# A change to a kernel

A Trainium2 kernel in raw Bass. Each change is traced through the code before it is run; then its result is given, and at the end why.

## The inputs

From the reference program:

~~~python
kernel_name = 'mk_decoder_preln_d1_seqx_r4_5aa9d0'
~~~

The reference program's inputs, by name, type and shape:

~~~text
x: float32 [8, 100, 256]
ctx_1024: float32 [8, 361, 256]
L0_attn_Wq: float32 [256, 256]
L0_attn_bq: float32 [256]
L0_attn_Wk: float32 [256, 256]
L0_attn_bk: float32 [256]
L0_attn_Wv: float32 [256, 256]
L0_attn_bv: float32 [256]
L0_attn_Wo: float32 [256, 256]
L0_attn_bo: float32 [256]
L0_attn_token_positions: int32 [512]
L0_xattn_W: float32 [256, 256]
L0_xattn_b: float32 [256]
L0_ffn_Wg: float32 [256, 8]
L0_ffn_W1: float32 [8, 256, 512]
L0_ffn_W2: float32 [8, 512, 256]
~~~

## The kernel

This version passes the check below. Parts that the changes do not touch are left out, as marked.

~~~python
import concourse.bass as bass
from concourse import mybir
from concourse.alu_op_type import AluOpType as ALU
from contextlib import ExitStack
B, S, D = 8, 100, 256
H, DK = 16, 16
M = 361
E, F = 8, 512
KC = D // 128
FC = F // 128
MC = [128, 128, M - 256]
CAP = B * S // E
EPS = 1e-5
QKW = 2 * D
# ... lines 15 to 20 stand in the diff
ROUNDS = (CAP + 7) // 8
SLOT = 128
NT = (B * S + E * (SLOT - 1)) // SLOT
CODED = 5
HOME = 2 * KC * F
NL = (B * S + SLOT - 1) // SLOT
R16 = 0
RA, RB = 64, 72
RSP = 80
RTOT, RLOW = 144, 208
RCW = 272
def decoder_layer(nc, x, ctx_t, ctx_n, wqkv_t, wo_t, biases, bv_cols, rope, w_x, b_x, wg, w1, w2,
                  router_const, tie_order, before, steps, out):
    fp32, bf16, fp16 = mybir.dt.float32, mybir.dt.bfloat16, mybir.dt.float16
    ACT = mybir.ActivationFunctionType
    AX = mybir.AxisListType
    stack = ExitStack()
    with stack:
        def sb(name, shape, dt=fp32):
            return stack.enter_context(nc.sbuf_tensor(name, shape, dt))
        def pb(name, shape):
            return stack.enter_context(nc.psum_tensor(name, shape, fp32))
        def sem(name):
            return stack.enter_context(nc.semaphore(name))
# ... lines 45 to 62 left out
        idf = sb("idf", [128, 128])
        rc = sb("rc", [64, RCW])
        bef_sb = sb("bef_sb", [S, 2 * S + B + SLOT])
        bef = bef_sb[:, 0:2 * S].rearrange("p (k s) -> p k s", k=2)
        stp = sb("stp", [S, NL + NT])
# ... lines 68 to 118 left out
        lg = sb("lg", [S, B, E])
        lmax = sb("lmax", [S, B])
        lgm = sb("lgm", [S, B, E])
        lge = sb("lge", [S, B, E])
        lsum = sb("lsum", [S, B])
        lrec = sb("lrec", [S, B])
        prob = sb("prob", [S, E, B])
        pTr = sb("pTr", [64, S])
        half = pT[:].rearrange("p h s -> p (h s)")[0:40, 0:4 * S]
        top = sb("top", [40, 8 * ROUNDS])
        joined = sb("joined", [8, CAP])
        thr8 = sb("thr8", [8, 1])
# ... lines 131 to 138 stand in the diff
            "p (e f) b -> p e f b", e=E) for i in (1, 2, 3))
        fours = pl[:, 4:6].rearrange("p h s -> p (h s)").rearrange("p (e f b) -> p e f b", e=E, b=B)
        twos = pl[:, 6:7].rearrange("p h s -> p (h s)").rearrange("p (e f b) -> p e f b", e=E, b=B)
        befb = pl[:, 1:3].rearrange("p h s -> p (h s)")[:, 0:2 * S].bitcast(bf16).rearrange("p (k s) -> p k s", k=2)
        def by_e(at, n=E):
            return t2[:, at:at + n * B].rearrange("p (e b) -> p e b", b=B)
        place_of, key, msk = by_e(0), by_e(64), by_e(128)
        chosen, chosen4, chosen2 = by_e(192), by_e(256, 4), by_e(288, 2)
        best = sb("best", [S, B])
        gate_of = sb("wmax", [S, B])
        hot = t2[:, 304:336].bitcast(bf16).rearrange("p (e b) -> p e b", e=E)
        upto, place, mine = t2[:, 336:345], by_e(352), by_e(416)
        tiles_of, mine_sum = t2[:, 480:489], t2[:, 496:504]
        load_e = sb("load_e", [S, E])
# ... lines 153 to 158 stand in the diff
        in_tile = qk[:, 168:168 + B * NT].rearrange("p (b t) -> p b t", b=B)
        who = sb("who", [S, B, NT], fp16)
        gate_parts = sb("gate_parts", [S, B, 3], bf16)
        gate_rest = [sb(f"gate_rest{n}", [S, B]) for n in range(2)]
        gate_in = qk[:, 0:B * 3 * NT // 2].bitcast(bf16).rearrange("p (b n t) -> p b n t", b=B, n=3)
        row_out = sb("row_out", [SLOT, NT], int32)
        row_in = sb("row_in", [SLOT, NT], int32)
        gate = sb("gate", [SLOT, NT])
        past = qk[0:1, 280:280 + NT * E].rearrange("p (t e) -> p t e", t=NT)
        eidf = sb("eidf", [1, NT])
        code = [sb(f"code{n}", [1, NT - CODED + 1]) for n in range(CODED - 2)]
        codes = sb("codes", [1, NT - CODED + 1], mybir.dt.int32)
# ... lines 171 to 185 left out
        rows = [old_ctx_n[:, t * DX:(t + 1) * DX] for t in range(NT)]
        z3 = [old_ctx_n[:, NT * DX + t * D:NT * DX + (t + 1) * D] for t in range(2)]
        table = nc.dram_tensor("table", (B * S, DX), fp32)[:]
        out_rows = out.rearrange("b s d -> (b s) d")
        pair = [pb(f"pair{i}", [128, 2, 512]) for i in range(4)]
        bank = [pair[i // 2][:, i % 2, :] for i in range(8)]
        ld = {n: sem("ld_" + n) for n in
              ("x0", "x", "wqkv", "rope", "bias", "wo", "wx", "ctx0", "ctx1", "ctx2", "ctx3", "rc")}
# ... lines 194 to 212 left out
        ph_made_a, ph_made_b = sem("ph_made_a"), sem("ph_made_b")
        pl_made = [sem("pl_made_a"), sem("pl_made_b")]
        av_made = [sem("av_made_a"), sem("av_made_b")]
        rec_made, o_ready = sem("rec_made"), sem("o_ready")
        oT_made, oT_kept = sem("oT_made"), sem("oT_kept")
        y_made, x1_ready = sem("y_made"), sem("x1_ready")
        z2_ready, z2T_made, z2T_kept = sem("z2_ready"), sem("z2T_made"), sem("z2T_kept")
        g_made, g_kept, c_kept = sem("g_made"), sem("g_kept"), sem("c_kept")
        a_made, mx_step, nb_ready = sem("a_made"), sem("mx_step"), sem("nb_ready")
        p2_ready, p2T_made, p2T_kept = sem("p2_ready"), sem("p2T_made"), sem("p2T_kept")
        r2_made, al_made, x2_ready = sem("r2_made"), sem("al_made"), sem("x2_ready")
# ... lines 224 to 230 stand in the diff
            sem(n) for n in ("prob_ready", "probT_kept", "top_ready", "thr8_ready", "counts_ready", "sel_ready"))
        hot_ready, ranks_made = sem("hot_ready"), sem("ranks_made")
        key_ready, gate_step, parts_ready = sem("key_ready"), sem("gate_step"), sem("parts_ready")
        lanes_made = sem("lanes_made")
        lane_ready, gates_ready = sem("lane_ready"), sem("gates_ready")
        rows_made, gates_made, rows_ready = sem("rows_made"), sem("gates_made"), sem("rows_ready")
        gathered = [sem(f"gathered{t}") for t in range(NT)]
        out_done = sem("out_done")
        xT_made, xh_made, xl_made = sem("xT_made"), sem("xh_made"), sem("xl_made")
        h_made, h_kept, hh_made, hl_made = sem("h_made"), sem("h_kept"), sem("hh_made"), sem("hl_made")
        turn_made = [sem(f"turn_made{n}") for n in range(TURNS)]
# ... lines 242 to 251 left out
        def tile_pipeline(step):
            for i in range(NT + LAG2):
                step(*[i - lag if 0 <= i - lag < NT else None for lag in (0, 1, LAG2)])
# ... lines 255 to 257 left out
        def half_of(a):
            return slice(8 * a, 8 * a + 8)
# ... lines 260 to 263 left out
        def _(sp):
# ... lines 265 to 283 left out
            def context_loaded(n):
                some = slice(2 * n, 2 * n + 2)
# ... lines 286 to 290 left out
            def constants_loaded():
                sp.dma_start(rc[:], router_const).then_inc(ld["rc"], 16)
                sp.dma_start(tie[:], tie_order.partition_broadcast(S)).then_inc(ld["rc"], 16)
                sp.dma_start(bef_sb[:], before).then_inc(ld["rc"], 16)
                sp.dma_start(stp[:], steps.partition_broadcast(S)).then_inc(ld["rc"], 16)
# ... lines 296 to 305 left out
            def rows_stored(b):
                sp.wait_ge(x2_ready, b + 1)
                sp.wait_ge(rstd_made[2], b + 1)
                sp.dma_start(table[b * S:(b + 1) * S, :], xs_rows[:, b, :]).then_inc(x2_stored, 16)
# ... lines 310 to 321 left out
            for t in range(NT):
# ... lines 323 to 330 left out
        def angles(n):
            return rope_sb[:, n].unsqueeze(2).to_broadcast([S, 2, H, DK])
# ... lines 333 to 335 left out
        def _(pool):
            nc.gpsimd.memset(eps[:], EPS).then_inc(pool_set, 1)
            nc.gpsimd.memset(mhalf[:], -0.5).then_inc(pool_set, 1)
            nc.gpsimd.memset(idf[:], 1.0).then_inc(mask_step, 1)
# ... lines 340 to 342 left out
            nc.gpsimd.affine_select(idf[:], idf[:], [[-1, 128]], ALU.is_equal, 0.0, base=0, channel_multiplier=1
# ... lines 344 to 373 left out
            def deviation(k, b, done):
# ... lines 375 to 380 left out
                nc.gpsimd.tensor_scalar(nmr[k][:], mv[k][:, 0:1], rstd[k][:], -1.0, ALU.mult, ALU.mult
# ... lines 382 to 386 left out
            def deviation3(b):
# ... lines 388 to 393 left out
                nc.gpsimd.tensor_scalar(xs_rows[:, b, D:D + 1], mv[2][:, 0:1], xs_rows[:, b, D + 1:D + 2], -1.0, ALU.mult,
                                        ALU.mult).then_inc(rstd_made[2], 1)
# ... lines 396 to 412 left out
            def pool_constants():
                pool.wait_ge(mask_step, 3)
                nc.gpsimd.affine_select(idm[0:S], idm[0:S], [[-1, 128]], ALU.is_equal, 0.0, base=0,
                                        channel_multiplier=1).then_inc(masks_made, 1)
                nc.gpsimd.affine_select(causb[:], causb[:], [[0, 4], [-1, S]], ALU.is_ge, -1e9, base=0,
                                        channel_multiplier=1).then_inc(masks_made, 1)
            def pool_fillers():
# ... lines 420 to 423 left out
                for c in range(KC):
                    nc.gpsimd.tensor_copy(bxw[:, c], bx[:, c:c + 1].to_broadcast([128, S])).then_inc(pool_set, 1)
                for c in range(KC):
                    nc.gpsimd.tensor_copy(bvw[:, c], bv[:, c:c + 1].to_broadcast([128, S])).then_inc(pool_set, 1)
                nc.gpsimd.memset(mrow[0:S], 0.0).then_inc(mask_step, 1)
                pool.wait_ge(mask_step, 4)
                nc.gpsimd.affine_select(mrow[0:S], mrow[0:S], [[0, H], [1, S]], ALU.is_ge, -1e9, base=0,
# ... lines 431 to 448 left out
                    pool_fillers()
            attentions(step)
            pool.wait_ge(ld["rc"], 64)
            pool.wait_ge(lg_kept, B)
            nc.gpsimd.tensor_copy(lanes, bef_sb[:, 2 * S + B:]).then_inc(lane_ready, 1)
            nc.gpsimd.tensor_copy(befb, bef).then_inc(lane_ready, 1)
            for e in range(E):
                last = nc.gpsimd.memset(upper[:, e, 0:e + 1], 0.0)
                if e < E - 1:
                    nc.gpsimd.memset(upper[:, e, e + 1:], 1.0)
# ... lines 459 to 465 stand in the diff
            pool.wait_ge(gate_step, 3)
            nc.gpsimd.tensor_add(fours, apart_by[:, :, 0:4], apart_by[:, :, 4:8]).then_inc(gate_step, 1)
            pool.wait_ge(gate_step, 4)
            nc.gpsimd.tensor_add(twos, fours[:, :, 0:2], fours[:, :, 2:4]).then_inc(gate_step, 1)
            pool.wait_ge(gate_step, 5)
# ... lines 471 to 476 stand in the diff
            nc.gpsimd.tensor_add(chosen4, chosen[:, 0:4], chosen[:, 4:8]).then_inc(gate_step, 1)
            pool.wait_ge(gate_step, 8)
            nc.gpsimd.tensor_add(chosen2, chosen4[:, 0:2], chosen4[:, 2:4]).then_inc(gate_step, 1)
            pool.wait_ge(gate_step, 9)
            nc.gpsimd.tensor_add(gate_of[:], chosen2[:, 0], chosen2[:, 1]).then_inc(gate_step, 1)
            pool.wait_ge(rows_ready, 1)
            nc.gpsimd.tensor_tensor(who[:], in_tile[:], bef_sb[:, 2 * S:2 * S + B].unsqueeze(2).to_broadcast([S, B, NT]),
                                    ALU.mult).then_inc(lane_ready, 1)
            left = gate_of
            pool.wait_ge(gate_step, 10)
            for n in range(3):
                nc.gpsimd.tensor_copy(gate_parts[:, :, n], left[:]).then_inc(gate_step if n < 2 else parts_ready, 1)
                if n < 2:
                    pool.wait_ge(gate_step, 2 * n + 11)
# ... lines 491 to 497 stand in the diff
                                             ).then_inc(gathered[t], 16)
            for t in range(GATHERS):
                rows_gathered(t)
            for t in range(NT):
                if t + GATHERS < NT:
                    rows_gathered(t + GATHERS)
                pool.wait_ge(out_ready, t + 1)
                nc.gpsimd.indirect_dma_start(out_rows, bass.IndirectOffsetOnAxis(row_out[:, t:t + 1], 0),
                                             rows[t][:, 0:D], None,
                                             bounds_check=B * S - 1, oob_is_err=False).then_inc(out_done, 16)
            pool.wait_ge(out_done, 16 * NT)
        @block.scalar
        def _(act):
            act.wait_ge(ident_made, 1)
            nc.scalar.copy(idh[:], idf[0:S, 0:S]).then_inc(masks_cast, 1)
# ... lines 513 to 529 left out
            def high(b, k, read):
                act.wait_ge(qk_ready, 2 * b + k + 1)
                at_least(act, read, b)
                nc.scalar.copy(st[:, k, :, 0:2 + k:1 + k, :],
                               qk[:, k * D:(k + 1) * D].rearrange("p (h o d) -> p h o d", h=H, o=1
                                                                  ).to_broadcast([S, H, 2, DK])).then_inc(hi_ready[k], 1)
# ... lines 536 to 555 left out
            def exp_a(b):
                act.wait_ge(s2_made[0], b + 1)
                at_least(act, pl_made[0], b)
                nc.scalar.activation(in_pairs(pT, 0), columns(pair[1]), ACT.Exp)
            def exp_high_a(b):
                at_least(act, av_made[0], b)
                nc.scalar.activation(in_pairs(ph, 0), columns(pair[1]), ACT.Exp).then_inc(ph_made_a, 1)
            def exp_b(b):
                act.wait_ge(s2_made[1], b + 1)
                at_least(act, pl_made[1], b)
                nc.scalar.activation(in_pairs(pT, 1), columns(pair[2]), ACT.Exp)
            def exp_high_b(b):
                at_least(act, av_made[1], b)
                nc.scalar.activation(in_pairs(ph, 1), columns(pair[2]), ACT.Exp).then_inc(ph_made_b, 1)
# ... lines 570 to 580 left out
                if b == 0:
                    act.wait_ge(m_kept, 2)
                for c in range(KC):
                    nc.scalar.activation(gT[:, c], bank[4][:, c * S:(c + 1) * S], ACT.Identity,
                                         bias=wb[:, c:c + 1]).then_inc(g_kept, 1)
            def exp2(b):
                act.wait_ge(nb_ready, b + 1)
                at_least(act, p2T_made, b)
                at_least(act, r2_made, b)
                nc.scalar.activation(p2[:], bank[6][0:S, 0:M], ACT.Exp, bias=nb[:], accum_out=l2[:]).then_inc(p2_ready, 1)
            def x2T_copied(b):
# ... lines 592 to 597 stand in the diff
            def w2_high(b):
                act.wait_ge(w_in[1], 16 * (b + 1))
                nc.scalar.copy(w2h[:, b].rearrange("p k f -> p (k f)"), w2_in[:]).then_inc(w_high[1], 1)
            def step(on):
                turn(on, 6, exp2)
                turn(on, 2, v_high)
                turn(on, 2, qT_copied)
                turn(on, 4, w1_high)
                turn(on, 4, oT_copied)
                turn(on, 5, g_copied)
                turn(on, 2, kT_copied)
                turn(on, 3, exp_a)
                turn(on, 0, norm1)
                turn(on, 3, exp_high_a)
                turn(on, 1, q_high)
# ... lines 613 to 618 stand in the diff
                turn(on, 2, w2_high)
# ... lines 620 to 627 stand in the diff
            nc.scalar.copy(pTr[:], bank[0][0:64, 0:S]).then_inc(to_half, 1)
            def step(a, b, c):
                if a is not None:
                    act.wait_ge(xT_made, a + 1)
                    at_least(act, h_made, a - 1)
                    nc.scalar.copy(xh[a % 2].rearrange("p c s -> p (c s)"), bank[0][:, 0:KC * SLOT]).then_inc(xh_made, 1)
                if b is not None:
                    act.wait_ge(h_made, b + 1)
                    at_least(act, hl_made, b - 1)
                    nc.scalar.activation(h[b % 2], bank[1 + b % 2], ACT.Gelu).then_inc(h_kept, 1)
                    act.wait_ge(h_kept, b + 1)
# ... lines 639 to 643 left out
        def _(dve):
# ... lines 645 to 661 left out
            def biases_turned():
                dve.wait_ge(ld["rope"], 16)
                dve.wait_ge(ld["bias"], 16)
                nc.vector.tensor_tensor(by_heads(rb[:]), by_heads(bias[:, 0:QKW]), angles(0), ALU.mult)
                for j in range(2):
                    last = nc.vector.tensor_tensor(by_heads(rb2)[:, :, :, j::2], by_heads(bias[:, 0:QKW])[:, :, :, 1 - j::2],
                                                   angles(1)[:, :, :, j::2], ALU.mult)
                last.then_inc(rb_step, 1)
                dve.wait_ge(rb_step, 1)
                nc.vector.tensor_tensor(rb[:], rb[:], rb2, ALU.add).then_inc(rb_step, 1)
# ... lines 672 to 674 left out
            def v_low(b):
                dve.wait_ge(vh_made, b + 1)
                nc.vector.tensor_tensor(vl[:, b % 2, :, 0:DK], bank[2][0:S, 0:D].rearrange("p (h d) -> p h d", h=H),
                                        vh[:, b % 2, :, 0:DK], ALU.subtract).then_inc(vl_made, 1)
            def rope_cos(b):
# ... lines 680 to 683 left out
                nc.vector.tensor_tensor(by_heads(t1[:]), by_heads(bank[1][0:S, 0:QKW]), angles(0), ALU.mult)
            def rope_sin(b):
                q = bank[1][0:S, 0:QKW]
                for j in range(2):
                    last = nc.vector.tensor_tensor(by_heads(t2[:])[:, :, :, j::2], by_heads(q)[:, :, :, 1 - j::2],
                                                   angles(1)[:, :, :, j::2], ALU.mult)
                last.then_inc(rope_step, 1)
            def rope_sum(b):
                dve.wait_ge(rope_step, b + 1)
                nc.vector.tensor_tensor(t1[:], t1[:], t2[:], ALU.add).then_inc(rope_made, 1)
            def heads_max(b, a, held):
                dve.wait_ge(s1_made[a], b + 1)
                at_least(dve, np_ready, b)
                return nc.vector.tensor_reduce(nmax[:, half_of(a)].rearrange("p (i n) -> p i n", i=2),
                                               held[0:S, :, 0:4 * S].rearrange("p i (n s) -> p i n s", n=4),
                                               AX.X, ALU.max, negate=True)
# ... lines 700 to 714 left out
            def reciprocals(b):
                dve.wait_ge(av_made[1], b + 1)
                nc.vector.reciprocal(rec[:], bank[0][0:S, 0:H * VW].rearrange("p (n d) -> p n d", n=H)[:, :, DK]
                                     ).then_inc(rec_made, 1)
            def heads_scaled(b):
                dve.wait_ge(rec_made, b + 1)
                at_least(dve, oT_made, b)
                nc.vector.tensor_tensor(o[:].rearrange("p (n d) -> p n d", n=H),
                                        bank[0][0:S, 0:H * VW].rearrange("p (n d) -> p n d", n=H)[:, :, 0:DK],
                                        rec[:].unsqueeze(2).to_broadcast([S, H, DK]), ALU.mult).then_inc(o_ready, 1)
            def x1(b):
                dve.wait_ge(y_made, b + 1)
                dve.wait_ge(xb_ready, b + 1)
                nc.vector.tensor_tensor(xs[:, b, :], bank[0][0:S, 0:D], xs[:, b, :], ALU.add).then_inc(x1_ready, 1)
# ... lines 729 to 731 left out
            def c_of_z2(b):
                dve.wait_ge(g_made, b + 1)
                dve.wait_ge(g_kept, 2 * b + 2)
                nc.vector.tensor_tensor(cq[:], bank[4][0:S, 2 * S:2 * S + 1], bb[:], ALU.add).then_inc(c_kept, 1)
            def row_max(b):
                dve.wait_ge(a_made, b + 1)
                nc.vector.tensor_reduce(mx1[:], bank[6][0:S, 0:M], AX.X, ALU.max, negate=True).then_inc(mx_step, 1)
            def negated(b):
# ... lines 740 to 742 left out
                nc.vector.tensor_scalar(nb[:], mx1[:], cq[:], cq[:], ALU.subtract, ALU.add).then_inc(nb_ready, 1)
            def reciprocal2(b):
                dve.wait_ge(p2_ready, b + 1)
                at_least(dve, x2_ready, b)
                nc.vector.reciprocal(r2[:], l2[:]).then_inc(r2_made, 1)
            def x2(b):
                dve.wait_ge(r2_made, b + 1)
                dve.wait_ge(al_made, b + 1)
                nc.vector.scalar_tensor_tensor(xs[:, b, :], bank[1][0:S, 0:D], r2[:], xs[:, b, :],
                                               ALU.mult, ALU.add).then_inc(x2_ready, 1)
# ... lines 753 to 755 left out
            def logits_kept(b):
                dve.wait_ge(lg_made, b + 1)
                dve.wait_ge(rstd_made[2], b + 1)
                nc.vector.tensor_scalar(lg[:, b, :], bank[7][0:S, 0:E], xs_rows[:, b, D + 1:D + 2], None, ALU.mult).then_inc(lg_kept, 1)
            def m_copied():
                dve.wait_ge(m_made, 1)
                nc.vector.tensor_copy(mx[:].rearrange("p c d -> p (c d)"), bank[6]).then_inc(m_kept, 1)
            def b_copied():
                dve.wait_ge(m_made, 2)
                nc.vector.tensor_copy(wb[:], bank[5][:, 0:KC])
                nc.vector.tensor_tensor(wg_sb[:], wg_sb[:], bank[5][:, 16:16 + E].unsqueeze(1).to_broadcast([128, KC, E]),
                                        ALU.subtract)
# ... lines 768 to 773 stand in the diff
                turn(on, 4, reciprocals)
                if on(3) == 0:
                    b_copied()
                turn(on, 4, heads_scaled)
                turn(on, 2, v_low)
                turn(on, 6, reciprocal2)
                if on(2) == 0:
                    m_copied()
                turn(on, 1, rope_cos)
                turn(on, 1, rope_sin)
                turn(on, 1, rope_sum)
                turn(on, 6, p2T_copied)
                turn(on, 5, c_of_z2)
                turn(on, 4, x1)
# ... lines 788 to 793 stand in the diff
                turn(on, 5, row_max)
                turn(on, 5, negated)
# ... lines 796 to 820 stand in the diff
                link(nc.vector.max(top[:, 8 * r:8 * r + 8], left))
                if r < ROUNDS - 1:
                    link(nc.vector.match_replace(half, top[:, 8 * r:8 * r + 8], left, -1.0))
                    left = half
            nc.vector.engine_nop().then_inc(to_top, 1)
# ... lines 826 to 842 stand in the diff
            dve.wait_ge(key_ready, 1)
            link(nc.vector.scalar_tensor_tensor(msk, selv, 16.0, key, ALU.mult, ALU.add))
            link(nc.vector.tensor_reduce(best[:], by_b(msk), AX.X, ALU.max))
            nc.vector.tensor_tensor(hot, msk, over_e(best[:]), ALU.is_equal).then_inc(hot_ready, 1)
            dve.wait_ge(ranks_made, 1)
            tot, ahead = (bank[5 + k][0:S, 0:E * B].rearrange("p (e b) -> p e b", e=E) for k in range(2))
            link(nc.vector.tensor_reduce(load_e[:], tot, AX.X, ALU.add))
            link(nc.vector.tensor_tensor(fills[:], load_e[:].unsqueeze(2).to_broadcast([S, E, NL]),
                                         stp[:, 0:NL].unsqueeze(1).to_broadcast([S, E, NL]), ALU.is_gt))
            dve.wait_ge(lane_ready, 3)
            link(nc.vector.tensor_reduce(tiles_of[:, 1:E + 1], fills[:], AX.X, ALU.add))
            link(nc.vector.tensor_tensor_scan(upto, one_row[:, 0:E + 1], tiles_of, 0.0, ALU.mult, ALU.add))
            dve.wait_ge(ranks_made, 2)
            link(nc.vector.scalar_tensor_tensor(place, upto[:, 0:E].unsqueeze(2).to_broadcast([S, E, B]), float(SLOT),
                                                ahead, ALU.mult, ALU.add))
            link(nc.vector.tensor_tensor(mine, place, hot, ALU.mult))
            link(nc.vector.tensor_reduce(mine_sum, by_b(mine), AX.X, ALU.add))
            link(nc.vector.tensor_copy(pos[:], mine_sum))
            link(nc.vector.tensor_scalar(tile[:], pos[:], 7, None, ALU.arith_shift_right))
            nc.vector.tensor_tensor(in_tile[:], tile[:].unsqueeze(2).to_broadcast([S, B, NT]),
# ... lines 863 to 871 stand in the diff
                                    ).then_inc(rows_ready, 1)
            link(nc.vector.tensor_scalar(row_out[:], found, float(B * S), None, ALU.add))
            link(nc.vector.tensor_tensor(past[:], end_e[0:1, :].unsqueeze(1).to_broadcast([1, NT, E]),
                                         stp[0:1, NL:NL + NT].unsqueeze(2).to_broadcast([1, NT, E]), ALU.is_le))
            link(nc.vector.tensor_reduce(eidf[:], past[:], AX.X, ALU.add))
            link(nc.vector.tensor_scalar(eidf[:], eidf[:], float(E - 1), None, ALU.min))
            W = NT - CODED + 1
            high = eidf[:, CODED - 1:CODED - 1 + W]
            for n in range(CODED - 2):
                at = CODED - 2 - n
                link(nc.vector.scalar_tensor_tensor(code[n][:], high, float(E), eidf[:, at:at + W], ALU.mult, ALU.add))
                high = code[n][:]
            nc.vector.scalar_tensor_tensor(codes[:], high, float(E), eidf[:, 0:W], ALU.mult, ALU.add
                                           ).then_inc(rows_ready, 1)
            dve.wait_ge(parts_ready, 1)
            nc.vector.tensor_tensor(gate_in[:], in_tile[:].unsqueeze(2).to_broadcast([S, B, 3, NT]),
                                    gate_parts[:].unsqueeze(3).to_broadcast([S, B, 3, NT]), ALU.mult
                                    ).then_inc(gates_ready, 1)
# ... lines 890 to 896 stand in the diff
            norm3(0)
            def step(a, b, c):
                if a is not None and a + 1 < NT:
                    norm3(a + 1)
                if a is not None:
                    dve.wait_ge(xh_made, a + 1)
                    nc.vector.tensor_tensor(xl[a % 2].rearrange("p c s -> p (c s)"), bank[0][:, 0:KC * SLOT],
                                            xh[a % 2].rearrange("p c s -> p (c s)"), ALU.subtract).then_inc(xl_made, 1)
                if b is not None:
                    dve.wait_ge(hh_made, b + 1)
                    nc.vector.tensor_tensor(h_parts[b % TURNS][:, F:], h[b % 2], h_parts[b % TURNS][:, 0:F], ALU.subtract
                                            ).then_inc(hl_made, 1)
                if c is not None:
                    dve.wait_ge(f_made, c + 1)
                    nc.vector.scalar_tensor_tensor(rows[c][:, 0:D], bank[3 + c % 2][:, 0:D], gate[:, c:c + 1],
                                                   rows[c][:, 0:D], ALU.mult, ALU.add).then_inc(out_ready, 1)
            tile_pipeline(step)
        @block.tensor
        def _(pe):
            mm = nc.tensor.matmul
# ... lines 917 to 922 left out
            def kept_busy(held, n):
                for _ in range(n):
                    mm(held[:, 0:112], idf[:], idf[:, 0:112], start=True, stop=True)
            def transposed(held, src):
                for c in range(KC):
                    last = nc.tensor.transpose(held[:, c * S:(c + 1) * S], src[:, c * 128:(c + 1) * 128], idf[0:S, 0:S])
# ... lines 929 to 933 left out
            def q_and_k(b):
# ... lines 935 to 938 left out
                for c in range(KC):
                    last = mm(bank[1][0:S, 0:QKW], z1T[:, c], wqkv[:, c, 0:QKW], start=(c == 0), stop=(c == KC - 1))
                last.then_inc(qk_made, 1)
            def values(b):
                vacated(b, (ph_made_a, 1, -2), (vl_made, 1, -1))
                for c in range(KC):
                    last = mm(bank[2][0:S, 0:D], z1T[:, c], wqkv[:, c, QKW:], start=(c == 0), stop=(c == KC - 1))
# ... lines 946 to 963 left out
            def products(b, a, held, left, right, masks):
                for i in range(2):
                    mm(held[:, i, 0:4 * S], *masks(i), start=True, stop=False)
                for j in range(4):
                    for i in range(2):
                        r = slice(64 * i, 64 * i + 3 * DK)
                        last = mm(held[:, i, j * S:(j + 1) * S], left[r, b % 2, 4 * a + j, :], right[r, b % 2, 4 * a + j, 0:S],
# ... lines 971 to 978 left out
            def scores_a(b):
                vacated(b, (kT_kept, 1, 0), (p2_ready, 1, -4), (max_made_a, 1, -1))
                vacated(b, (oT_kept, 1, -2), (lg_kept, 1, -6), (x2T_kept, 1, -6), (max_made_a, 1, -1))
# ... lines 982 to 1010 left out
            def heads(b, a):
                pe.wait_ge(pl_made[a], b + 1)
                for n in range(8 * a, 8 * a + 8):
                    h = head(n)
                    for p, w in ((ph, vh), (ph, vl), (pl, vh)):
                        last = mm(bank[0][:, n * VW:(n + 1) * VW], p[:, n, :], w[:, b % 2, h, :],
# ... lines 1017 to 1024 left out
            def o_transposed(b):
                pe.wait_ge(o_ready, b + 1)
                vacated(b, (lg_kept, 1, -4), (x2T_kept, 1, -4), (max_made_a, 1, 1), (oT_kept, 1, -1))
                transposed(bank[7], o).then_inc(oT_made, 1)
            def projected(b):
# ... lines 1030 to 1033 left out
                for c in range(KC):
                    last = mm(bank[0][0:S, 0:D], oT[:, c], wo[:, c], start=(c == 0), stop=(c == KC - 1))
                last.then_inc(y_made, 1)
            def set_up_m():
                pe.wait_ge(ld["wx"], 64)
                for c in range(KC):
                    for k in range(KC):
                        last = mm(bank[6][:, c * D:(c + 1) * D], wx[:, k, 128 * c:128 * c + 128], wx[:, k, :],
                                  start=(k == 0), stop=(k == KC - 1))
                last.then_inc(m_made, 1)
            def set_up_b():
                pe.wait_ge(pool_set, 8)
                pe.wait_ge(ld["wo"], 16)
                for c in range(KC):
                    for k in range(KC):
                        mm(bank[5][:, c:c + 1], wx[:, k, 128 * c:128 * c + 128], bx[:, k:k + 1],
                           start=(k == 0), stop=(k == KC - 1))
                for k in range(KC):
                    mm(bank[5][:, 16:16 + E], means[:], wg_sb[:, k], start=(k == 0), stop=(k == KC - 1))
                for k in range(KC):
                    mm(bank[5][0:S, KC:KC + 1], bxw[:, k], bx[:, k:k + 1], start=(k == 0), stop=(k == KC - 1))
                for k in range(KC):
                    last = mm(bank[5][0:S, D:2 * D], bvw[:, k], wo[:, k], start=(k == 0), stop=(k == KC - 1))
# ... lines 1057 to 1063 left out
            def g_of_z2(b):
# ... lines 1065 to 1068 left out
                for j in range(KC):
                    for c in range(KC):
                        mm(bank[4][:, j * S:(j + 1) * S], mx[:, c, 128 * j:128 * j + 128], z2T[:, c],
                           start=(c == 0), stop=(c == KC - 1))
                for c in range(KC):
                    last = mm(bank[4][0:S, 2 * S:2 * S + 1], z2T[:, c], wb[:, c:c + 1], start=(c == 0), stop=(c == KC - 1))
                last.then_inc(g_made, 1)
            def alignment(b):
# ... lines 1077 to 1082 left out
                for c in range(KC):
                    last = mm(bank[6][0:S, 0:M], gT[:, c], ctxT[:, b, c, :], start=(c == 0), stop=(c == KC - 1))
                last.then_inc(a_made, 1)
            def p2_transposed(b):
# ... lines 1087 to 1090 left out
                for c in range(3):
                    last = nc.tensor.transpose(bank[5][0:MC[c], c * S:(c + 1) * S], p2[:, c * 128:c * 128 + MC[c]],
                                               idf[0:S, 0:S])
                last.then_inc(p2T_made, 1)
            def aligned(b):
                pe.wait_ge(p2T_kept, 2 * b + 2)
                vacated(b, (max_made_b, 1, 4), (rope_step, 1, 5), (x2_ready, 1, -1))
                for c in range(3):
                    last = mm(bank[1][0:S, 0:D], p2T[0:MC[c], c], ctxN[0:MC[c], b, c, :], start=(c == 0), stop=(c == 2))
                last.then_inc(al_made, 1)
            def x2_transposed(b):
                pe.wait_ge(x2_ready, b + 1)
                vacated(b, (max_made_a, 1, 5), (oT_kept, 1, 3), (lg_kept, 1, -1), (x2T_kept, 1, -1))
                transposed(bank[7], xs[:, b, :]).then_inc(x2T_made, 1)
            def logits(b):
# ... lines 1106 to 1108 left out
                vacated(b, (x2T_kept, 1, 0), (max_made_a, 1, 5), (oT_kept, 1, 3), (lg_kept, 1, -1))
                for c in range(KC):
                    last = mm(bank[7][0:S, 0:E], x2T[:, c], wg_sb[:, c], start=(c == 0), stop=(c == KC - 1))
                last.then_inc(lg_made, 1)
            def step(on):
# ... lines 1114 to 1125 left out
                turn(on, 7, logits)
                if on(1) == 0:
                    set_up_m()
                turn(on, 3, heads_b)
                turn(on, 1, q_transposed)
                turn(on, 0, q_and_k)
                turn(on, 4, g_of_z2)
                turn(on, 3, o_transposed)
                turn(on, 1, k_transposed)
                turn(on, 5, p2_transposed)
                turn(on, 2, columns_a)
# ... lines 1137 to 1148 stand in the diff
            pe.wait_ge(to_top, 1)
            mm(bank[2][0:8, 0:CAP], idf[32:40, 32:40], top[32:40, 0:CAP], start=True, stop=True).then_inc(top_made, 1)
# ... lines 1151 to 1158 stand in the diff
            pe.wait_ge(hot_ready, 1)
            pe.wait_ge(lg_kept, B)
            pe.wait_ge(lane_ready, 2)
            mm(bank[5][0:S, 0:E * B], befb[:, 1], hot.rearrange("p e b -> p (e b)"), start=True, stop=True
               ).then_inc(ranks_made, 1)
            ahead = bank[6][0:S, 0:E * B].rearrange("p (e b) -> p e b", e=E)
            mm(ahead, befb[:, 0], hot, start=True, stop=False)
            for d in range(1, B):
                last = mm(ahead[:, :, d:], befb[:, 1], hot[:, :, 0:B - d], start=False, stop=(d == B - 1))
            last.then_inc(ranks_made, 1)
# ... lines 1169 to 1175 stand in the diff
            pe.wait_ge(gates_ready, 1)
            for b in range(B):
                last = mm(bank[7][:, 0:3 * NT], in_lane[:, b, :], gate_in[:, b].rearrange("p n t -> p (n t)"),
                          start=(b == 0), stop=(b == B - 1))
            last.then_inc(gates_made, 1)
            pe.wait_ge(w_low[0], 2 * E)
            pe.wait_ge(w_low[1], 2 * E)
            pe.wait_ge(rows_ready, 3)
            home = {}
            def chunk(w, t, at, width):
                return w[:, bass.ds(home[t] + 2 * at, 2 * width)].bitcast(fp16)
# ... lines 1187 to 1190 left out
            def step(a, b, c):
                if a is not None:
                    pe.wait_ge(z3_made, a + 1)
                    at_least(pe, xl_made, a)
                    for n in range(KC):
                        last = nc.tensor.transpose(bank[0][:, n * SLOT:(n + 1) * SLOT],
                                                   z3[a % 2][:, n * 128:(n + 1) * 128], idf[:])
                    last.then_inc(xT_made, 1)
                if b is not None:
                    if b % (CODED - 1) == 0 and b + CODED <= NT or b == NT - 1:
                        experts(min(b, NT - CODED))
                    pe.wait_ge(xl_made, b + 1)
                    at_least(pe, h_kept, b - 1)
                    for n in range(KC):
                        for xp, wp in ((xh, w1hb), (xh, w1lb), (xl, w1hb)):
                            last = mm(bank[1 + b % 2], xp[b % 2][:, n], chunk(wp, b, n * F, F),
                                      start=(n == 0 and xp is xh and wp is w1hb), stop=(n == KC - 1 and xp is xl))
                    last.then_inc(h_made, 1)
                if c is not None:
                    pe.wait_ge(turn_made[c % TURNS], 16 * (c // TURNS + 1))
                    at_least(pe, out_ready, c - 1)
                    for f in range(FC):
                        for low, wp in ((0, w2hb), (0, w2lb), (FC, w2hb)):
                            last = mm(bank[3 + c % 2][:, 0:D], turned[c % len(turned)][:, low + f], chunk(wp, c, f * D, D),
# ... lines 1215 to 1217 left out
def shape_constants():
# ... lines 1219 to 1225 left out
    for k, table in enumerate((cos, sin)):
        rope[:, k, 0] = table * DK ** -0.5
        rope[:, k, 1] = table
    rc = np.zeros((64, RCW), np.float32)
    for e in range(E):
        for b in range(B):
            k = e * B + b
            rc[k, R16 + 16 * (b % 4) + 2 * e + b // 4] = 1
            rc[e, RSP + k] = 1
            rc[k, RTOT + e * B:RTOT + (e + 1) * B] = -1
            rc[k, RLOW + k + 1:RLOW + (e + 1) * B] = -1
        rc[2 * e, RA + e] = 1
        rc[2 * e + 1, RB + e] = 1
    return {"rope": rope, "router_const": rc,
            "tie_order": np.arange(E, 0, -1, dtype=np.float32),
            "before": np.concatenate([np.triu(np.ones((S, S), np.float32), 1), np.ones((S, S), np.float32),
                                      np.arange(B * S, dtype=np.float32).reshape(B, S).T - B * S,
                                      np.tile(np.arange(SLOT, dtype=np.float32), (S, 1))], axis=1),
            "steps": np.concatenate([SLOT * np.arange(NL), np.arange(NT)]).astype(np.float32)}
def kernel(**inputs):
# ... lines 1246 to 1252 left out
    data = {
# ... lines 1254 to 1267 left out
        "before": None, "steps": None,
# ... lines 1269 to 1280 left out
~~~

## The check

Each version is built for the chip and then run in the instruction-level simulator with its race detector on. The run must end, and the outputs must be finite and agree with the reference within bounds. A version can fail by a data race, a semaphore race, a deadlock, NaN or inf, wrong values, a read of memory that it has not written, or a refusal by the build. The simulator fills memory that was never written with NaN and refuses most reads of bytes that still belong to an earlier tile.

## Change 1, to the kernel above

~~~diff
--- before.py
+++ after.py
@@ -15,6 +15,7 @@
 LAGS = 7
 DX = D + 2
 LAG2 = 4
+SOON, LATE = slice(0, 6), slice(6, 8)
 TURNS = 3
 GATHERS = 11
 VW = DK + 1
@@ -131,8 +132,8 @@
         gt = t1[0:64, 0 * S:1 * S]
         eq = t1[0:64, 1 * S:2 * S]
         cum = t1[0:64, 2 * S:3 * S]
-        ngt = sb("ngt", [64, 1])
-        room = sb("room", [64, 1])
+        tied8 = sb("tied8", [8, CAP])
+        ntied8 = sb("ntied8", [8, 1])
         tied = t1[0:64, 3 * S:4 * S]
         sel = t1[0:64, 4 * S:5 * S]
         above, apart_by, upper = (pl[:, 4 * i:4 * i + 4].rearrange("p h (k b) -> p (h k) b", b=B).rearrange(
@@ -153,6 +154,7 @@
         fills = sb("fills", [S, E, NL])
         end_e = upto[:, 1:E + 1]
         int32 = mybir.dt.int32
+        first_row = sb("first_row", [128, 1], int32)
         pos, lane, tile = (sb(n, [S, B], int32) for n in ("pos", "lane", "tile"))
         lanes = pl[:, 0]
         in_lane = ph[:, 0:B]
@@ -224,7 +226,7 @@
         x2T_made, x2T_kept, x2_stored = sem("x2T_made"), sem("x2T_kept"), sem("x2_stored")
         z3_made = sem("z3_made")
         lg_made, lg_kept = sem("lg_made"), sem("lg_kept")
-        route_step, lge_ready = sem("route_step"), sem("lge_ready")
+        route_step, lge_ready, first_set = sem("route_step"), sem("lge_ready"), sem("first_set")
         above_made, half_made, top_made, thr_made, room_made, sel_made = (
             sem(n) for n in ("above_made", "half_made", "top_made", "thr_made", "room_made", "sel_made"))
         to_probT, to_half, to_top, to_thr, to_room, to_sel = (
@@ -459,7 +461,7 @@
             last.then_inc(gate_step, 1)
             nc.gpsimd.memset(tiles_of, 0.0).then_inc(lane_ready, 1)
             pool.wait_ge(gate_step, 1)
-            pool.wait_ge(above_made, 1)
+            pool.wait_ge(above_made, 2)
             nc.gpsimd.tensor_tensor(above, above, upper, ALU.mult).then_inc(gate_step, 1)
             pool.wait_ge(gate_step, 2)
             nc.gpsimd.tensor_sub(apart_by, above, above.rearrange("p e f b -> p f e b")).then_inc(gate_step, 1)
@@ -471,6 +473,12 @@
             nc.gpsimd.tensor_add(place_of, twos[:, :, 0], twos[:, :, 1]).then_inc(gate_step, 1)
             pool.wait_ge(gate_step, 6)
             nc.gpsimd.tensor_sub(key, place_of, tie[:].unsqueeze(2).to_broadcast([S, E, B])).then_inc(key_ready, 1)
+            pool.wait_ge(x2_stored, 16 * B)
+            pool.wait_ge(gate_step, 6)
+            nc.gpsimd.memset(first_row[:], 0).then_inc(first_set, 1)
+            pool.wait_ge(first_set, 1)
+            nc.gpsimd.indirect_dma_start(rows[NT - 1], None, table, bass.IndirectOffsetOnAxis(first_row[:, 0:1], 0)
+                                         ).then_inc(gathered[NT - 1], 16)
             pool.wait_ge(hot_ready, 1)
             nc.gpsimd.tensor_tensor(chosen, prob[:], hot, ALU.mult).then_inc(gate_step, 1)
             pool.wait_ge(gate_step, 7)
@@ -491,7 +499,7 @@
                     nc.gpsimd.tensor_sub(gate_rest[n][:], left[:], gate_parts[:, :, n]).then_inc(gate_step, 1)
                     pool.wait_ge(gate_step, 2 * n + 12)
                     left = gate_rest[n]
-            pool.wait_ge(x2_stored, 16 * B)
+            pool.wait_ge(gathered[NT - 1], 16)
             pool.wait_ge(rows_ready, 2)
             def rows_gathered(t):
                 nc.gpsimd.indirect_dma_start(rows[t], None, table, bass.IndirectOffsetOnAxis(row_in[:, t:t + 1], 0)
@@ -592,6 +600,9 @@
                 act.wait_ge(x2T_made, b + 1)
                 at_least(act, lg_made, b)
                 nc.scalar.copy(x2T[:].rearrange("p c s -> p (c s)"), bank[7][:, 0:KC * S]).then_inc(x2T_kept, 1)
+            def exponentials(g, ready):
+                act.wait_ge(route_step, ready)
+                nc.scalar.activation(lge[:, g], lgm[:, g], ACT.Exp).then_inc(lge_ready, 1)
             def w1_high(b):
                 act.wait_ge(w_in[0], 16 * (b + 1))
                 nc.scalar.copy(w1h[:, b].rearrange("p k f -> p (k f)"), w1_in[:]).then_inc(w_high[0], 1)
@@ -613,6 +624,8 @@
                 turn(on, 3, exp_b)
                 turn(on, 3, exp_high_b)
                 turn(on, 7, x2T_copied)
+                if on(7) == B - 2:
+                    exponentials(SOON, 2)
                 turn(on, 4, norm2)
                 turn(on, 0, z1T_copied)
                 turn(on, 1, k_high)
@@ -620,8 +633,7 @@
                 turn(on, 4, z2T_copied)
                 turn(on, 2, maxima_copied)
             attentions(step)
-            act.wait_ge(route_step, 2)
-            nc.scalar.activation(lge[:], lgm[:], ACT.Exp).then_inc(lge_ready, 1)
+            exponentials(LATE, 6)
             act.wait_ge(pads_set, 8)
             nc.scalar.activation(vh[:, 0, 0, 0:1], vl[:, 0, 0, DK:VW], ACT.Gelu)
             act.wait_ge(half_made, 2)
@@ -768,6 +780,28 @@
                 nc.vector.tensor_copy(bb[:], bank[5][0:S, KC:KC + 1])
                 nc.vector.tensor_tensor(bias[:, 2 * D:], bias[:, 2 * D:], bank[5][0:S, D:2 * D], ALU.add
                                         ).then_inc(m_kept, 1)
+            steps = [0]
+            def link(ins):
+                steps[0] += 1
+                ins.then_inc(route_step, 1)
+                dve.wait_ge(route_step, steps[0])
+            def off_maximum(g, made):
+                n = g.stop - g.start
+                dve.wait_ge(lg_kept, g.stop)
+                link(nc.vector.tensor_reduce(lmax[:, g], lg[:, g], AX.X, ALU.max))
+                link(nc.vector.tensor_tensor(lgm[:, g], lg[:, g], lmax[:, g].unsqueeze(2).to_broadcast([S, n, E]),
+                                             ALU.subtract))
+            def probabilities(g, made):
+                n = g.stop - g.start
+                dve.wait_ge(lge_ready, made)
+                link(nc.vector.tensor_reduce(lsum[:, g], lge[:, g], AX.X, ALU.add))
+                link(nc.vector.reciprocal(lrec[:, g], lsum[:, g]))
+                nc.vector.tensor_tensor(prob[:, :, g], lge[:, g].rearrange("p b e -> p e b"),
+                                        lrec[:, g].unsqueeze(1).to_broadcast([S, E, n]), ALU.mult).then_inc(to_probT, 1)
+                dve.wait_ge(to_probT, made)
+                nc.vector.tensor_tensor(above[..., g], prob[:, :, g].unsqueeze(2).to_broadcast([S, E, E, n]),
+                                        prob[:, :, g].unsqueeze(1).to_broadcast([S, E, E, n]), ALU.is_ge
+                                        ).then_inc(above_made, 1)
             pads()
             def step(on):
                 turn(on, 0, stats1)
@@ -788,6 +822,10 @@
                 turn(on, 4, stats2)
                 turn(on, 2, max_a)
                 turn(on, 7, stats3)
+                if on(7) == B - 2:
+                    off_maximum(SOON, 1)
+                if on(7) == B - 1:
+                    probabilities(SOON, 1)
                 turn(on, 2, max_b)
                 turn(on, 3, p_low_a)
                 turn(on, 3, p_low_b)
@@ -796,25 +834,11 @@
                 turn(on, 6, x2)
                 turn(on, 7, logits_kept)
             attentions(step)
-            steps = [0]
-            def link(ins):
-                steps[0] += 1
-                ins.then_inc(route_step, 1)
-                dve.wait_ge(route_step, steps[0])
             def over_e(ap):
                 return ap.unsqueeze(1).to_broadcast([S, E, B])
             by_b = lambda t: t[:].rearrange("p e b -> p b e")
-            dve.wait_ge(lg_kept, B)
-            link(nc.vector.tensor_reduce(lmax[:], lg[:], AX.X, ALU.max))
-            link(nc.vector.tensor_tensor(lgm[:], lg[:], lmax[:].unsqueeze(2).to_broadcast([S, B, E]), ALU.subtract))
-            dve.wait_ge(lge_ready, 1)
-            link(nc.vector.tensor_reduce(lsum[:], lge[:], AX.X, ALU.add))
-            link(nc.vector.reciprocal(lrec[:], lsum[:]))
-            nc.vector.tensor_tensor(prob[:], lge[:].rearrange("p b e -> p e b"), over_e(lrec[:]),
-                                    ALU.mult).then_inc(to_probT, 1)
-            dve.wait_ge(to_probT, 1)
-            nc.vector.tensor_tensor(above, prob[:].unsqueeze(2).to_broadcast([S, E, E, B]),
-                                    prob[:].unsqueeze(1).to_broadcast([S, E, E, B]), ALU.is_ge).then_inc(above_made, 1)
+            off_maximum(LATE, 2)
+            probabilities(LATE, 2)
             dve.wait_ge(half_made, 1)
             left = bank[1][0:40, 0:4 * S]
             for r in range(ROUNDS):
@@ -826,17 +850,18 @@
             dve.wait_ge(top_made, 1)
             link(nc.vector.tensor_tensor(joined[:], bank[2][0:8, 0:CAP][:, ::-1], top[0:8, 0:CAP], ALU.max))
             nc.vector.tensor_reduce(thr8[:], joined[:], AX.X, ALU.min).then_inc(to_thr, 1)
+            dve.wait_ge(to_thr, 1)
+            link(nc.vector.tensor_scalar(tied8[:], joined[:], thr8[:], None, ALU.is_equal))
+            link(nc.vector.tensor_reduce(ntied8[:], tied8[:], AX.X, ALU.add))
             dve.wait_ge(to_half, 1)
             dve.wait_ge(thr_made, 1)
             thr = bank[3][0:64, 0:1]
-            link(nc.vector.tensor_scalar(gt[:], pTr[:], thr, None, ALU.is_gt))
-            link(nc.vector.tensor_reduce(ngt[:], gt[:], AX.X, ALU.add))
             link(nc.vector.tensor_scalar(eq[:], pTr[:], thr, None, ALU.is_equal))
             nc.vector.tensor_tensor_scan(cum[:], ones[:], eq[:], 0.0, ALU.mult, ALU.add).then_inc(to_room, 1)
+            link(nc.vector.tensor_scalar(gt[:], pTr[:], thr, None, ALU.is_gt))
             dve.wait_ge(to_room, 1)
             dve.wait_ge(room_made, 1)
-            link(nc.vector.tensor_scalar(room[:], bank[3][0:64, 2:3], float(CAP), None, ALU.add))
-            link(nc.vector.scalar_tensor_tensor(tied[:], cum[:], room[:], eq[:], ALU.is_le, ALU.mult))
+            link(nc.vector.scalar_tensor_tensor(tied[:], cum[:], bank[2][0:64, 2:3], eq[:], ALU.is_le, ALU.mult))
             nc.vector.tensor_tensor(sel[:], tied[:], gt[:], ALU.max).then_inc(to_sel, 1)
             dve.wait_ge(sel_made, 1)
             selv = bank[4][0:S, 0:64].rearrange("p (e b) -> p e b", e=E)
@@ -863,9 +888,11 @@
                                     stp[:, NL:NL + NT].unsqueeze(1).to_broadcast([S, B, NT]), ALU.is_equal
                                     ).then_inc(rows_ready, 1)
             link(nc.vector.tensor_scalar(lane[:], pos[:], SLOT - 1, None, ALU.bitwise_and))
-            for b in range(B):
-                nc.vector.tensor_tensor(in_lane[:, b, :], lanes, lane[:, b:b + 1].to_broadcast([S, SLOT]),
-                                        ALU.is_equal).then_inc(lanes_made, 1)
+            for a in range(2):
+                four = slice(4 * a, 4 * a + 4)
+                nc.vector.tensor_tensor(in_lane[:, four, :], lanes.unsqueeze(1).to_broadcast([S, 4, SLOT]),
+                                        lane[:, four].unsqueeze(2).to_broadcast([S, 4, SLOT]), ALU.is_equal
+                                        ).then_inc(lanes_made, 1)
             dve.wait_ge(rows_made, 1)
             found = bank[4][:, 0:NT]
             nc.vector.tensor_scalar(row_in[:], found, float(B * S), float(B * S - 1), ALU.add, ALU.min
@@ -890,7 +917,7 @@
             dve.wait_ge(gates_made, 1)
             link(nc.vector.tensor_reduce(gate[:], bank[7][:, 0:3 * NT].rearrange("p (n t) -> p t n", n=3), AX.X, ALU.add))
             def norm3(t):
-                dve.wait_ge(gathered[t], 16)
+                dve.wait_ge(gathered[t], 16 if t < NT - 1 else 32)
                 at_least(dve, xT_made, t - 1)
                 nc.vector.tensor_scalar(z3[t % 2], rows[t][:, 0:D], rows[t][:, D + 1:D + 2], rows[t][:, D:D + 1],
                                         ALU.mult, ALU.add).then_inc(z3_made, 1)
@@ -1137,12 +1164,14 @@
                 turn(on, 3, projected)
                 turn(on, 1, scores_a)
             attentions(step)
-            pe.wait_ge(to_probT, 1)
-            for j in range(4):
-                for i in range(2):
-                    last = mm(bank[1][32 * i:32 * i + 8, j * S:(j + 1) * S], prob[:, :, 4 * i + j], idf[0:S, 0:S],
-                              start=True, stop=True)
-            last.then_inc(half_made, 1)
+            def probT(g, made):
+                pe.wait_ge(to_probT, made)
+                for b in range(g.start, g.stop):
+                    last = mm(bank[1][32 * (b // 4):32 * (b // 4) + 8, b % 4 * S:(b % 4 + 1) * S], prob[:, :, b],
+                              idf[0:S, 0:S], start=True, stop=True)
+                return last
+            probT(SOON, 1)
+            probT(LATE, 2).then_inc(half_made, 1)
             nc.tensor.transpose(bank[0][0:64, 0:S], prob[:].rearrange("p e b -> p (e b)"), idf[0:S, 0:S]
                                 ).then_inc(half_made, 1)
             pe.wait_ge(ld["rc"], 64)
@@ -1151,8 +1180,8 @@
             pe.wait_ge(to_thr, 1)
             mm(bank[3][0:64, 0:1], rc[0:8, RSP:RSP + 64], thr8[:], start=True, stop=True).then_inc(thr_made, 1)
             pe.wait_ge(to_room, 1)
-            mm(bank[3][0:64, 2:3], rc[:, RTOT:RTOT + 64], ngt[:], start=True, stop=False)
-            mm(bank[3][0:64, 2:3], rc[:, RLOW:RLOW + 64], cum[:, S - 1:S], start=False, stop=True
+            mm(bank[2][0:64, 2:3], rc[0:8, RSP:RSP + 64], ntied8[:], start=True, stop=False)
+            mm(bank[2][0:64, 2:3], rc[:, RLOW:RLOW + 64], cum[:, S - 1:S], start=False, stop=True
                ).then_inc(room_made, 1)
             pe.wait_ge(to_sel, 1)
             nc.tensor.transpose(bank[4][0:S, 0:64], sel[:], idf[0:64, 0:64]).then_inc(sel_made, 1)
@@ -1169,7 +1198,7 @@
             kept_busy(bank[0], 6)
             pe.wait_ge(lane_ready, 4)
             for b in range(B):
-                pe.wait_ge(lanes_made, b + 1)
+                pe.wait_ge(lanes_made, b // 4 + 1)
                 last = mm(bank[4][:, 0:NT], in_lane[:, b, :], who[:, b, :], start=(b == 0), stop=(b == B - 1))
             last.then_inc(rows_made, 1)
             kept_busy(bank[0], 5)
~~~

### Trace

**1. Hunks, in order.**
- Slices `SOON` = 0..5 and `LATE` = 6..7.
- `ngt`, `room` are dropped; `tied8` [8,100] and `ntied8` [8,1] are added, about 400 B net per partition. `first_row` [128,1] int32 and semaphore `first_set` are added.
- Pool: `above_made` is waited to 2. A warm-up gather of table row 0 goes into `rows[NT-1]`, with `gathered[NT-1]` += 16. The `x2_stored` wait moves earlier.
- ACT: `exponentials(g, ready)` runs once inside the pipeline and once after it.
- DVE: `link` moves ahead of the loop; `off_maximum` and `probabilities` run in two parts. The threshold code uses `tied8`/`ntied8`, and room is read from bank 2. `in_lane` is made in two instructions. `norm3` waits 32 for the last tile.
- PE: `probT` in two parts, the room product in bank 2, and the `lanes_made` wait at `b // 4 + 1`.

**2. `route_step` counts.** SOON `off_maximum` links 1, 2; SOON `probabilities` links 3, 4; LATE `off_maximum` links 5, 6; LATE `probabilities` links 7, 8. ACT waits 2 and then 6. Can a later increment meet ACT's wait of 2 early? Increment 3 comes only after `lge_ready` 1, which ACT posts after that wait. The same holds for 7 and `lge_ready` 2. Both waits are exact.

**3. Placement in the pipeline, and deadlock.** With LAGS = 7, `on(7) == 6` is step 13. `off_maximum(SOON)` waits `lg_kept` 6; `logits_kept(5)` was issued on the same queue at step 12. ACT at step 13 does `exp2(7)` and then `x2T_copied(6)`, which needs `x2_ready` 7 (DVE `x2(6)`, step 12) through PE; then it waits `route_step` 2, posted by DVE in step 13. DVE at step 14 waits `lge_ready` 1, which needs nothing from DVE's step 14. No cycle appears in the printed lines. LATE waits `lg_kept` 8, after `logits_kept(7)`.

**4. `above` is written early, inside the loop.** `above` is `pl[:, 4:8]`, read by `heads` as `(pl, vh)`. Is a head still reading? At step 14, `on(3)` would be 11, so no `p_low` remains. `heads(7, ...)` ran at step 10, and DVE itself waited `av_made[1]` ≥ 8 in `reciprocals(7)` at step 11. PE matmuls complete in program order, so both halves have been read. Pool writes into this region only after `above_made` 2. Closed.

**5. Shapes of the `above` operation.** `above[..., g]` is [S,8,8,6] with steps 64, 8, 1. The first input has steps 8, 0, 1 and the second 0, 8, 1. That is three free dimensions each; the old first input already needed three. `LATE` has n = 2. All 8 values of b are covered, 6 + 2. In `prob`, e has step B and the slices are disjoint.

**6. `prob` between DVE and PE.** Can PE's `probT(SOON)` read `prob[:, :, 0..5]` while DVE writes `prob[:, :, 6:8]`? Yes, in time; the bytes are different, interleaved 6 and 2 per expert. The SOON read follows `to_probT` 1, the increment on the SOON write. LATE and the full transpose follow `to_probT` 2. `above` reads its own slice after `wait_ge(to_probT, made)`. No shared byte.

**7. Bank 1 for `probT`.** For b = 0 the target is partitions 0:8, column 0; b = 5 gives 32:40, column S; b = 7 gives 32:40, column 3S. That equals the old (i, j) map. The previous occupant, `aligned(7)`, was read by `x2(7)`; PE waited `x2_ready` 8 in `x2_transposed(7)` before leaving the loop. Each product has `start=True` and none accumulates, so clearing bits loses no data, as the Trainium skill's PSUM page says of `first_mm`. DVE reads bank 1 only after `half_made` 1, on the last matmul.

**8. Is the tie count right?** Old room was CAP minus the number above threshold, minus the lower batches' equals. `joined` takes max of one sorted half and the other reversed over 100 columns, which is exactly the top 100 of the union. Its minimum is the threshold, so entries equal to it number 100 − ngt. `rc[e, RSP + k] = 1` spreads `ntied8[e]` to every k of expert e; `RLOW` still subtracts the lower b. The `float(CAP)` addition is no longer needed. The values are small integers.

**9. Order around `tied8`.** `thr8` is waited with `to_thr` 1 before its use as scalar. `tied8` and `ntied8` are linked before the scan that posts `to_room`, so PE's `to_room` wait orders `ntied8` and `cum`. `gt` is issued after the scan: it writes t1 columns 0:S, while the scan reads `eq` (S:2S) and writes `cum` (2S:3S). `gt` is linked before `sel`.

**10. Bank 2 and bank 3.** `gt` reads `thr` in bank 3 while PE may already write room. Would they collide? Room now goes to `bank[2][0:64, 2:3]`, another bank. Bank 2 held the `top_made` product; its reader `joined` was linked before `to_thr` and `to_room`. The two room products use K = 8 and K = 64, both from row 0, so they share row group 0 and are not separate row tiles; the second accumulates in the same columns with `start=False`. DVE waits `room_made` before reading. The pointer scalar in PSUM beside SBUF `cum` and `eq` all start in quadrant 0; there is no tensor input from PSUM. Legal.

**11. Warm-up gather.** `gate_step` reaches 6 with `place_of`, already waited. The memset of `first_row` is waited through `first_set` 1 before the DMA reads it. All table rows are stored at `x2_stored` 128. Does the destination still hold context? `rows[13]` lies in `old_ctx_n` columns 3354..3611; attention's last reader chain is `aligned(7)` → `al_made` → `x2(7)` → `x2_ready` → `rows_stored(7)` → `x2_stored`. The definition of `old_ctx_n` is left out, so any other occupant cannot be judged. The source index 0 repeats; the Trainium skill's DMA page allows repeated sources.

**12. `gathered[13]`.** The warm-up brings it to 16; Pool waits 16 before any real gather; the real gather for t = 13 (issued at t = 2, since GATHERS = 11) brings it to 32. `norm3(13)` waits 32, the others 16. Both writes to `rows[13]` are ordered. Moving `x2_stored` ahead of `hot_ready` could block Pool: SP's `rows_stored` needs only `x2_ready` and `rstd_made[2]`, both produced before, and `key_ready` is posted earlier.

**13. `in_lane`.** a = 0 writes b 0..3, a = 1 writes 4..7. PE waits 1 for b = 0..3 and 2 for b = 4..7. `lane` is linked first, and `lanes` was covered by DVE's `lane_ready` 3 wait. Output and both broadcasts are [S,4,128]; counts agree.

**14. Weighing.** No fault came out of the printed lines. The riskiest new access is the early DMA into `rows[NT - 1]`, closed by `pool.wait_ge(x2_stored, 16 * B)` and, for the second write, `pool.wait_ge(gathered[NT - 1], 16)`; the next is the early `above` write, closed by the `av_made[1]` wait. The left-out occupants of `old_ctx_n` remain as residual doubt. The forecast is that the version passes.

Verdict before the run: it passes the check (chance of passing: 86 in 100).

### Result

The version passed the check. It also gave the right result on a Trainium2 chip.

## Why change 1 passed

A near version failed with a data race:

~~~text
PsumBankConflict: PSUM bank conflict (core 0): PE WRITE(pair1) and the earlier DVE READ(pair1) both use PSUM bank 3, partitions 0-31, and nothing orders them: the earlier instruction is DVE instruction #270 and engine PE is only synchronized with DVE instructions through #269.
Prior Instruction I-2071 : DVE TensorScalarPtr out=[dt.float32@t1_set:[[512, 64], [1, 100]]] in=[dt.float32@pTr_set:[[100, 64], [1, 100]], dt.float32@pair1_set+512:[[1024, 64], [1, 1]]] op0=AluOpType.is_gt reverse0=False op1=AluOpType.bypass reverse1=False apply_transpose=False is_tensor_scalar_addr=False is_scalar_tensor_tensor=False is_tensor_tensor_scan=False negate_second_output=False  update:S[route_step]++1
[cut]
~~~

From that version to this one:

~~~diff
--- before.py
+++ after.py
@@ -862,5 +862,5 @@
             dve.wait_ge(to_room, 1)
             dve.wait_ge(room_made, 1)
-            link(nc.vector.scalar_tensor_tensor(tied[:], cum[:], bank[3][0:64, 2:3], eq[:], ALU.is_le, ALU.mult))
+            link(nc.vector.scalar_tensor_tensor(tied[:], cum[:], bank[2][0:64, 2:3], eq[:], ALU.is_le, ALU.mult))
             nc.vector.tensor_tensor(sel[:], tied[:], gt[:], ALU.max).then_inc(to_sel, 1)
             dve.wait_ge(sel_made, 1)
@@ -1181,6 +1181,6 @@
             mm(bank[3][0:64, 0:1], rc[0:8, RSP:RSP + 64], thr8[:], start=True, stop=True).then_inc(thr_made, 1)
             pe.wait_ge(to_room, 1)
-            mm(bank[3][0:64, 2:3], rc[0:8, RSP:RSP + 64], ntied8[:], start=True, stop=False)
-            mm(bank[3][0:64, 2:3], rc[:, RLOW:RLOW + 64], cum[:, S - 1:S], start=False, stop=True
+            mm(bank[2][0:64, 2:3], rc[0:8, RSP:RSP + 64], ntied8[:], start=True, stop=False)
+            mm(bank[2][0:64, 2:3], rc[:, RLOW:RLOW + 64], cum[:, S - 1:S], start=False, stop=True
                ).then_inc(room_made, 1)
             pe.wait_ge(to_sel, 1)
~~~

The easiest place to break is the move of `gt` behind the scan that posts `to_room`. The instruction `link(nc.vector.tensor_scalar(gt[:], pTr[:], thr, None, ALU.is_gt))` still reads `thr` in bank 3, while PE, released by `to_room` alone, starts the room products. Nothing makes PE wait for that read. The version holds because the products write `bank[2][0:64, 2:3]`, and DVE reads the same place after `room_made`. Bank 2's earlier reader, the `joined` operation, is linked before `to_thr` and `to_room`, so it has finished.

The near version kept the products in bank 3. Its message names the pair: DVE #270, `is_gt` on `pTr_set` with the scalar at `pair1_set+512`, against a PE write to the same bank 3, partitions 0-31. PE was synchronized only through #269, likely the scan. Before the change, `gt` was linked ahead of the scan, so `to_room` covered its read and bank 3 was safe.

The deciding rule is that two engines may not use one bank and quadrant without order, even at different columns (0 and 2 here). It comes from the message and from the Trainium skill's PSUM page. The near version on a chip: not run.

The trace in hindsight. The forecast was right. Step 10 decided it: it asked whether `gt` reading `thr` in bank 3 would collide with PE and closed that with `bank[2][0:64, 2:3]`, and it checked bank 2's former reader. 

The counts hold on recounting: `route_step` 2 and 6, `rows[13]` at columns 3354..3611, and `gathered[13]` at 16 then 32. Step 11 left the occupants of `old_ctx_n` open because its definition is left out; step 3 rested on printed lines only. The simulator pass settles both for the simulator, and the chip run gave the right result. Step 14 ranked the early gather as riskiest, whereas the near version broke at the place step 10 closed.

To carry over. When an instruction that reads a PSUM bank is moved behind the increment that releases PE, check whether PE's next write falls in the same bank and quadrant, at whatever column, and move that write to a bank whose readers are already waited for or restore the order.
